# A change to a kernel

A Trainium2 kernel in Tile for eight cores. Each change is traced through the code before it is run; then its result is given, and at the end why.

## The inputs

From the reference program:

~~~python
kernel_name = 'mk_flamingo_gated_d1_seqx_r8_c419df'
~~~

The reference program's inputs, by name, type and shape, before any split over the cores:

~~~text
x: bfloat16 [8, 256, 128]
ctx_1024: bfloat16 [8, 512, 128]
g_xattn: bfloat16 [1]
g_ffn: bfloat16 [1]
L0_xattn_ln_gamma: bfloat16 [128]
L0_xattn_ln_beta: bfloat16 [128]
L0_xattn_w_q: bfloat16 [128, 1024]
L0_xattn_w_kv: bfloat16 [128, 2048]
L0_xattn_w_out: bfloat16 [1024, 128]
L0_xattn_b_out: bfloat16 [128]
L0_xattn_gate: bfloat16 [1]
L0_ffn_gate_w: bfloat16 [128, 8]
L0_ffn_w1: bfloat16 [8, 128, 512]
L0_ffn_w2: bfloat16 [8, 512, 128]
~~~

## The kernel

This version passes the check below.

~~~python
import math
from concourse import bass, mybir
from concourse.libnrt import PhysicalAddress, get_dma_mask_from_physical, logical_to_physical_core_id
_AX = ("core_a", "core_b", "hbm")
F32 = mybir.dt.float32
BF = mybir.dt.bfloat16
I32 = mybir.dt.int32
ACT = mybir.ActivationFunctionType
ALU = mybir.AluOpType
ENG = mybir.EngineType
X = mybir.AxisListType.X
def input_shard_spec():
    return {"x": (_AX, None, None), "ctx_1024": (_AX, None, None)}
def kernel(tc, ins, outs):
    nc = tc.nc
    out = outs[0]
    V, S, G, T = nc.vector, nc.scalar, nc.gpsimd, nc.tensor
    NP = 8
    CAP = 160.0
    EPS = 1e-5
    with (
        tc.manual_schedule(engines={ENG.PE, ENG.Activation, ENG.DVE}),
        tc.sbuf_pool(name="const", bufs=1) as cp,
        tc.sbuf_pool(name="work", bufs=3) as wp,
        tc.psum_pool(name="ps_j", bufs=3) as psj,
    ):
        S.preload_act_table_set("natural_log_exp_and_others")
        x_sb = cp.tile([128, 2, 128], BF, name="x_sb")
        ctx_sb = cp.tile([128, 4, 128], BF, name="ctx_sb")
        wqa = cp.tile([128, 256], BF, name="wqa")
        wqb = cp.tile([128, 768], BF, name="wqb")
        wka = cp.tile([128, 256], BF, name="wka")
        wkb = cp.tile([128, 768], BF, name="wkb")
        wv = cp.tile([128, 1024], BF, name="wv")
        wo = cp.tile([128, 8, 128], BF, name="wo")
        w1 = cp.tile([128, 8, 512], BF, name="w1")
        w2 = cp.tile([128, 8, 4, 128], BF, name="w2")
        gw = cp.tile([128, 8], BF, name="gw")
        gb = cp.tile([128, 2], BF, name="gb")
        brow = cp.tile([1, 128], BF, name="brow")
        bcol = cp.tile([128, 1], BF, name="bcol")
        gta = cp.tile([128, 2], BF, name="gta")
        gtf = cp.tile([128, 1], BF, name="gtf")
        nc.sync.dma_start(out=x_sb[:], in_=ins["x"][0].rearrange("(p q) d -> p q d", q=2))
        nc.scalar.dma_start(out=ctx_sb[:], in_=ins["ctx_1024"][0].rearrange("(p k) d -> p k d", k=4))
        nc.sync.dma_start(out=wka[:], in_=ins["L0_xattn_w_kv"][:, 0:256])
        nc.scalar.dma_start(out=gb[:, 0:1], in_=ins["L0_xattn_ln_gamma"][:].unsqueeze(1))
        nc.sync.dma_start(out=gb[:, 1:2], in_=ins["L0_xattn_ln_beta"][:].unsqueeze(1))
        nc.sync.dma_start(out=wqa[:], in_=ins["L0_xattn_w_q"][:, 0:256])
        nc.sync.dma_start(out=wv[:], in_=ins["L0_xattn_w_kv"][:, 1024:2048])
        nc.sync.dma_start(out=wkb[:], in_=ins["L0_xattn_w_kv"][:, 256:1024])
        nc.sync.dma_start(out=wqb[:], in_=ins["L0_xattn_w_q"][:, 256:1024])
        nc.sync.dma_start(out=wo[:], in_=ins["L0_xattn_w_out"].rearrange("(c p) d -> p c d", p=128))
        nc.sync.dma_start(out=bcol[:], in_=ins["L0_xattn_b_out"][:].unsqueeze(1))
        nc.sync.dma_start(out=w1[:], in_=ins["L0_ffn_w1"].rearrange("e d f -> d e f"))
        nc.sync.dma_start(out=w2[:], in_=ins["L0_ffn_w2"].rearrange("e (p c) d -> p e c d", c=4))
        ident = cp.tile([128, 128], BF, name="ident")
        tri = cp.tile([128, 128], BF, name="tri")
        ones = cp.tile([128, 256], BF, name="ones")
        onef = cp.tile([128, 1], F32, name="onef")
        gg = cp.tile([128, 18], BF, name="gg")
        warm = cp.tile([128, 512], BF, name="warm")
        wgt = cp.tile([128, 2, 8], F32, name="wgt")
        eps1 = cp.tile([128, 1], F32, name="eps1")
        eps2 = cp.tile([128, 1], F32, name="eps2")
        every = cp.tile([128, 8, 256], BF, name="every")
        allc = cp.tile([1, 8, 8], BF, name="allc")
        rmask = cp.tile([1, 8, 128], BF, name="rmask")
        vaug = cp.tile([128, 4, 16, 66], BF, name="vaug")
        V.memset(ones[:], 1.0)
        V.memset(warm[:], 0.0)
        V.memset(eps1[:], EPS)
        V.memset(eps2[:], EPS * EPS)
        V.memset(onef[:], 1.0)
        V.memset(vaug[:, :, :, 64:65], 1.0)
        V.memset(gg[:, 8:9], 1.0 / 128)
        V.memset(gg[:, 17:18], 0.0)
        G.dma_start(out=gta[:, 0:1], in_=ins["g_xattn"][:].partition_broadcast(128))
        G.dma_start(out=gta[:, 1:2], in_=ins["L0_xattn_gate"][:].partition_broadcast(128))
        G.affine_select(out=ident[:], in_=ones[:, 0:128], compare_op=ALU.is_equal, fill=0.0, base=0, pattern=[[-1, 128]], channel_multiplier=1)
        G.dma_start(out=brow[:], in_=ins["L0_xattn_b_out"][:].unsqueeze(0))
        G.dma_start(out=gw[:], in_=ins["L0_ffn_gate_w"][:, :])
        G.dma_start(out=gtf[:], in_=ins["g_ffn"][:].partition_broadcast(128))
        pid = nc.partition_id()
        tabd = nc.inline_tensor(_rank_table(), name="rank_table")
        G.dma_start(out=rmask[:], in_=tabd[bass.ds(pid, 1), :].rearrange("a (r e) -> a r e", e=128))
        def warmup(n, cols=512):
            d = psj.tile([128, 512], F32, name="wu", tag="pj")
            for i in range(n):
                T.matmul(d[:, 0:cols], ones[:, 0:128], warm[:, 0:cols], start=True, stop=True)
        warmup(5)
        ctxT = cp.tile([128, 512], BF, name="ctxT")
        tp = psj.tile([128, 4, 128], BF, name="tp", tag="pj")
        for k in range(4):
            T.transpose(tp[:, k, :], ctx_sb[:, k, :], ident[:])
        st = cp.tile([128, 2, 6], F32, name="st")
        mv = cp.tile([128, 2, 2], F32, name="mv")
        r1 = cp.tile([128, 2], F32, name="r1")
        xh = cp.tile([128, 2, 128], BF, name="xh")
        xc = cp.tile([128, 2, 128], BF, name="xc")
        for q in range(2):
            V.bn_stats(st[:, q, :], x_sb[:, q, :])
        for q in range(2):
            V.bn_aggr(mv[:, q, :], st[:, q, :])
        S.activation(r1[:], mv[:, :, 1], ACT.Ln, bias=eps2[:], scale=1.0 + EPS)
        S.activation(r1[:], r1[:], ACT.Exp, scale=-0.5)
        S.copy(ctxT[:], tp[:].rearrange("p a b -> p (a b)"))
        gbf = cp.tile([128, 2], F32, name="gbf")
        for q in range(2):
            V.tensor_scalar(xh[:, q, :], x_sb[:, q, :], mv[:, q, 0:1], r1[:, q:q + 1], op0=ALU.subtract, op1=ALU.mult)
        V.tensor_copy(gbf[:], gb[:])
        for q in range(2):
            G.tensor_scalar(xc[:, q, :], x_sb[:, q, :], mv[:, q, 0:1], None, op0=ALU.subtract)
        tga = cp.tile([128, 2], F32, name="tga")
        tgf = cp.tile([128, 1], F32, name="tgf")
        gx = cp.tile([128, 1], F32, name="gx")
        def tanh(dst, src):
            S.activation(dst[:], src[:], ACT.Exp, scale=2.0)
            S.activation(dst[:], dst[:], ACT.Ln, bias=onef[:])
            S.activation(dst[:], dst[:], ACT.Exp, scale=-1.0)
            G.tensor_scalar(dst[:], dst[:], -2.0, 1.0, op0=ALU.mult, op1=ALU.add)
        tanh(tga, gta)
        G.tensor_tensor(gx[:], tga[:, 0:1], tga[:, 1:2], op=ALU.mult)
        for q in range(2):
            ks = slice(q * 64, q * 64 + 64)
            G.affine_select(out=tri[ks].rearrange("p (a b) -> p a b", a=2), in_=ones[ks, 0:128].rearrange("p (a b) -> p a b", a=2), compare_op=ALU.is_ge, fill=0.0, base=-q, pattern=[[1, 2], [2, 64]], channel_multiplier=-2)
        G.iota(wgt[:], pattern=[[0, 2], [-1, 8]], base=8, channel_multiplier=0, allow_small_or_imprecise_dtypes=True)
        G.memset(allc[:], 0.0)
        wsa = cp.tile([128, 8, 64], F32, name="wsa")
        wsb = cp.tile([128, 8, 32], F32, name="wsb")
        woc = cp.tile([128, 8, 128], BF, name="woc")
        G.tensor_tensor(wsa[:], wo[:, :, 0:64], wo[:, :, 64:128], op=ALU.add)
        a, b, n = wsa, wsb, 32
        while n >= 1:
            G.tensor_tensor(b[:, :, 0:n], a[:, :, 0:n], a[:, :, n:2 * n], op=ALU.add)
            a, b, n = b, a, n // 2
        G.tensor_scalar(a[:, :, 0:1], a[:, :, 0:1], 1.0 / 128, None, op0=ALU.mult)
        G.tensor_tensor(woc[:], wo[:], a[:, :, 0:1].to_broadcast([128, 8, 128]), op=ALU.subtract)
        G.memset(every[:], 0.0)
        xT = cp.tile([128, 256], BF, name="xT")
        qT = cp.tile([128, NP, 256], BF, name="qT")
        kT = cp.tile([128, NP, 512], BF, name="kT")
        recall = cp.tile([128, NP, 2, 2, 1], F32, name="recall")
        aTall = cp.tile([128, NP, 2, 128], BF, name="aTall")
        x2 = cp.tile([128, 2, 128], F32, name="x2")
        xcT = cp.tile([128, 256], BF, name="xcT")
        xr = cp.tile([128, 256], BF, name="xr")
        bh = cp.tile([1, 18], BF, name="bh")
        bc = cp.tile([1, 128], BF, name="bc")
        woT = cp.tile([128, 8, 128], BF, name="woT")
        wgg = cp.tile([128, 8, 18], BF, name="wgg")
        pts, pvs, ats = {}, {}, {}
        def proj_k(p, ev=None):
            a = psj.tile([128, 512], F32, name="kq", tag="pj")
            w = wka[:, p * 128:(p + 1) * 128] if p < 2 else wkb[:, (p - 2) * 128:(p - 1) * 128]
            T.matmul(a[:], w, ctxT[:], start=True, stop=True)
            (ev or V.tensor_copy)(kT[:, p, :], a[:])
        def proj_q(p, n=2, ev=None):
            b = psj.tile([128, n, 256], F32, name="qq", tag="pj")
            for i in range(n):
                r = p + i
                w = wqa[:, r * 128:(r + 1) * 128] if r < 2 else wqb[:, (r - 2) * 128:(r - 1) * 128]
                T.matmul(b[:, i], w, xT[:], start=True, stop=True)
            (ev or V.tensor_copy)(qT[:, p:p + n, :], b[:])
        def proj_v(j, kk):
            a = psj.tile([128, 2, 4, 64], F32, name="vv", tag="pj")
            for i in range(2):
                k = kk * 2 + i
                T.matmul(a[:, i], ctxT[:, k * 128:(k + 1) * 128], wv[:, j * 256:j * 256 + 256], start=True, stop=True)
            V.tensor_scalar(vaug[:, kk * 2:kk * 2 + 2, j * 4:j * 4 + 4, 0:64], a[:], gx[:], None, op0=ALU.mult)
        with (
            tc.psum_pool(name="ps_s", bufs=2) as pss,
            tc.psum_pool(name="ps_o", bufs=1) as pso,
        ):
            opT = pso.tile([128, 256], F32, name="opT", tag="op")
            def smm(p, kh):
                sc = pss.tile([128, 2, 2, 256], F32, name="sc", tag="sc")
                for i in range(2):
                    kc = kh * 2 + i
                    for h in range(2):
                        T.matmul(sc[:, h, i, :], kT[h * 64:h * 64 + 64, p, kc * 128:(kc + 1) * 128], qT[h * 64:h * 64 + 64, p, :], start=True, stop=True)
                pts[p, kh] = sc
            def sexp(p, kh):
                pt = wp.tile([128, 2, 2, 256], BF, name="pt", tag="pt", bufs=5)
                S.activation(pt[:], pts[p, kh][:], ACT.Exp, scale=0.125)
                pts[p, kh] = pt
            def pvmm(p, kh):
                if kh == 0:
                    pvs[p] = psj.tile([128, 2, 2, 65], F32, name="pv", tag="pj")
                pv, pt = pvs[p], pts[p, kh]
                for i in range(2):
                    kc = kh * 2 + i
                    for h in range(2):
                        for q in range(2):
                            first = kh == 0 and i == 0 and h == 0 and q == 0
                            T.matmul(pv[:, q, h, :], pt[:, h, i, q * 128:(q + 1) * 128], vaug[:, kc, 2 * p + h, 0:65], start=first, stop=(kc == 3), skip_group_check=True)
            def norm(p):
                pv = pvs[p]
                V.reciprocal(recall[:, p], pv[:, :, :, 64:65])
                at = wp.tile([128, 2, 2, 64], BF, name="at", tag="at")
                V.tensor_tensor(at[:], pv[:, :, :, 0:64], recall[:, p].to_broadcast([128, 2, 2, 64]), op=ALU.mult)
                ats[p] = at
            def outp(p, copy=True):
                at = ats[p]
                ta = psj.tile([128, 2, 128], BF, name="ta", tag="pj")
                for q in range(2):
                    T.transpose(ta[:, q, :], at[:, q, :, :].rearrange("p h d -> p (h d)"), ident[:])
                if copy:
                    V.tensor_copy(aTall[:, p], ta[:])
                ats[p] = ta
            def outT(p):
                if p == 0:
                    T.matmul(opT[:], bc[:], ones[0:1, :], start=True, stop=False, skip_group_check=True)
                    for q in range(2):
                        T.matmul(opT[:].rearrange("p (h q j) -> p q h j", h=2, q=2)[:, q], xc[:, q, :], ident[:].rearrange("p (h j) -> p h j", h=2), start=False, stop=False, skip_group_check=True)
                T.matmul(opT[:], woc[:, p, :], aTall[:, p].rearrange("p a b -> p (a b)"), start=False, stop=(p == NP - 1), skip_group_check=True)
            def logits(lg, p):
                for q in range(2):
                    if p < 0:
                        T.matmul(lg[:, q, :], ones[0:1, 0:128], bh[:], start=(q == 0), stop=False, skip_group_check=True)
                        T.matmul(lg[:, q, :], xr[:, q * 128:(q + 1) * 128], gg[:], start=False, stop=False, skip_group_check=True)
                    else:
                        T.matmul(lg[:, q, :], aTall[:, p, q, :], wgg[:, p, :], start=False, stop=(p == NP - 1), skip_group_check=True)
            warmup(1)
            tx = psj.tile([128, 2, 128], BF, name="tx", tag="pj")
            for q in range(2):
                T.transpose(tx[:, q, :], xh[:, q, :], ident[:])
            V.tensor_scalar(xT[:].rearrange("p (h q j) -> p q h j", h=2, q=2), tx[:].rearrange("p q (h j) -> p q h j", h=2), gbf[:, 0:1], gbf[:, 1:2], op0=ALU.mult, op1=ALU.add)
            proj_k(0, S.copy)
            txr = pss.tile([128, 2, 128], BF, name="txr", tag="sc")
            for q in range(2):
                T.transpose(txr[:, q, :], x_sb[:, q, :], ident[:])
            S.copy(xr[:].rearrange("p (h q j) -> p q h j", h=2, q=2), txr[:].rearrange("p q (h j) -> p q h j", h=2))
            proj_q(0, 1)
            proj_k(1, None)
            smm(0, 0)
            sexp(0, 0)
            proj_v(0, 0)
            proj_q(1, 1)
            smm(0, 1)
            sexp(0, 1)
            proj_v(0, 1)
            proj_k(2)
            bf = cp.tile([1, 128], F32, name="bf")
            bg = cp.tile([1, 9], F32, name="bg")
            def small():
                bs = cp.tile([1, 1], F32, name="bs")
                V.tensor_scalar(bf[:], brow[:], gx[0:1, :], 0.0, op0=ALU.mult, op1=ALU.add, accum_out=bs[:])
                G.tensor_scalar(bs[:], bs[:], 1.0 / 128, None, op0=ALU.mult)
                G.tensor_scalar(bc[:], bf[:], bs[:], None, op0=ALU.subtract)
            def small2():
                gf = cp.tile([128, 8], F32, name="gf")
                gm = psj.tile([128, 8], F32, name="gm", tag="pj")
                T.matmul(gm[:], ones[:, 0:128], gw[:], start=True, stop=True)
                V.scalar_tensor_tensor(gf[:], gm[:], -1.0 / 128, gw[:], op0=ALU.mult, op1=ALU.add)
                G.tensor_copy(gg[:, 0:8], gf[:])
                G.tensor_tensor(gg[:, 9:17], gf[:], gg[:, 0:8], op=ALU.subtract)
            def small3():
                gm = psj.tile([1, 9], F32, name="gm", tag="pj")
                T.matmul(gm[:], bcol[:], gg[:, 0:9], start=True, stop=False)
                T.matmul(gm[:], bcol[:], gg[:, 9:18], start=False, stop=True)
                V.tensor_scalar(bg[:], gm[:], gx[0:1, :], None, op0=ALU.mult)
                G.tensor_copy(bh[:, 0:9], bg[:])
                G.tensor_tensor(bh[:, 9:18], bg[:], bh[:, 0:9], op=ALU.subtract)
            def wot(i):
                tw = psj.tile([128, 4, 128], BF, name="tw", tag="pj")
                for c in range(4):
                    T.transpose(tw[:, c, :], wo[:, i * 4 + c, :], ident[:])
                S.copy(woT[:, i * 4:i * 4 + 4, :], tw[:])
            def wog():
                wp_ = psj.tile([128, 8, 18], F32, name="wp_", tag="pj")
                for c in range(8):
                    T.matmul(wp_[:, c, :], woT[:, c, :], gg[:], start=(c == 0), stop=True, skip_group_check=True)
                wf = cp.tile([128, 8, 9], F32, name="wf")
                V.tensor_reduce(wf[:], wp_[:].rearrange("p c (h e) -> p c e h", h=2), axis=X, op=ALU.add)
                G.tensor_copy(wgg[:, :, 0:9], wf[:])
                G.tensor_tensor(wgg[:, :, 9:18], wf[:], wgg[:, :, 0:9], op=ALU.subtract)
            before = {p: [lambda p=p: proj_k(p + 2)] for p in range(1, 6)}
            after = {
                0: [small, lambda: proj_v(1, 0), lambda: proj_q(3, 1, S.copy)],
                1: [lambda: proj_v(1, 1), lambda: proj_q(4, 2, S.copy)],
                2: [small2, lambda: proj_v(2, 0)],
                3: [lambda: proj_v(2, 1), lambda: proj_q(6, 2, S.copy)],
                4: [lambda: proj_v(3, 0), lambda: wot(0)],
                5: [lambda: proj_v(3, 1), lambda: wot(1), small3],
                6: [wog, lambda: tanh(tgf, gtf)],
            }
            for p in range(NP - 1):
                smm(p + 1, 0)
                sexp(p + 1, 0)
                smm(p + 1, 1)
                if p == 0:
                    proj_q(2, 1, S.copy)
                sexp(p + 1, 1)
                if p > 0:
                    outp(p - 1)
                for f in before.get(p, []):
                    f()
                pvmm(p, 0)
                pvmm(p, 1)
                norm(p)
                for f in after.get(p, []):
                    f()
            p = NP - 1
            pvmm(p, 0)
            outp(p - 1)
            pvmm(p, 1)
            lg = psj.tile([128, 2, 18], F32, name="lg", tag="pj")
            wz = psj.tile([128, 512], F32, name="wz", tag="pj")
            def fill(n, cols):
                for i in range(n):
                    T.matmul(wz[:, 0:cols], ones[:, 0:128], warm[:, 0:cols], start=True, stop=True)
            g1 = cp.tile([128, NP * 4], F32, name="g1")
            g2 = cp.tile([128, NP * 4], F32, name="g2")
            good = cp.tile([128, 1], F32, name="good")
            ngood = cp.tile([1, 1], I32, name="ngood")
            rcf = recall[:].rearrange("p a b c d -> p (a b c d)")
            pv = pvs[p]
            V.reciprocal(recall[:, p], pv[:, :, :, 64:65])
            tas, tz = [], []
            for q in range(2):
                at = wp.tile([128, 2, 64], BF, name="at", tag="at")
                V.tensor_tensor(at[:], pv[:, q, :, 0:64], recall[:, p, q].to_broadcast([128, 2, 64]), op=ALU.mult)
                tas.append(at)
                if q == 0:
                    V.tensor_scalar(g1[:], rcf, 1e-30, None, op0=ALU.is_ge)
            V.scalar_tensor_tensor(g2[:], rcf, 1e30, g1[:], op0=ALU.is_le, op1=ALU.mult, accum_out=good[:])
            for i in range(0, 5):
                outT(i)
            for q in range(2):
                ta = pss.tile([128, 128], BF, name="ta", tag="sc")
                T.transpose(ta[:], tas[q][:].rearrange("p h d -> p (h d)"), ident[:])
                tz.append(ta)
                outT(5 + q)
            gp = psj.tile([1, 1], F32, name="gp", tag="pj")
            T.matmul(gp[:], good[:], onef[:], start=True, stop=True)
            for q in range(2):
                V.tensor_copy(aTall[:, p, q], tz[q][:])
            S.copy(ngood[:], gp[:])
            for i in range(-1, 3):
                logits(lg, i)
            outT(p)
            S.copy(xcT[:], opT[:])
            for i in range(3, NP):
                logits(lg, i)
            fill(1, 128)
            flag = nc.values_load(ngood[:], min_val=0, max_val=128 * NP * 4, skip_runtime_bounds_check_because="the value is only compared, never used as an address")
            with tc.If(flag < 128 * NP * 4):
                _exact_attention(tc, nc, cp, pss, psj, NP, qT, kT, vaug, ident, aTall)
                logits(lg, -1)
                for p in range(NP):
                    outT(p)
                    logits(lg, p)
                S.copy(xcT[:], opT[:])
        with (
            tc.psum_pool(name="ps_h", bufs=3) as psh,
            tc.psum_pool(name="ps_y", bufs=2) as psy,
        ):
            st2 = cp.tile([128, 2, 6], F32, name="st2")
            mv2 = cp.tile([128, 2, 2], F32, name="mv2")
            r2 = cp.tile([128, 2], F32, name="r2")
            lv = cp.tile([128, 2], F32, name="lv")
            lgs = cp.tile([128, 2, 9], F32, name="lgs")
            mx = cp.tile([128, 2, 1], F32, name="mx")
            ls = cp.tile([128, 2, 8], F32, name="ls")
            eq = cp.tile([128, 2, 8], F32, name="eq")
            m2 = cp.tile([128, 2, 1], F32, name="m2")
            oh = cp.tile([128, 2, 8], BF, name="oh")
            ohf = cp.tile([128, 2, 8], F32, name="ohf")
            ohw = cp.tile([128, 2, 8], F32, name="ohw")
            cnt = cp.tile([1, 8], BF, name="cnt")
            pe = cp.tile([128, 2, 8], F32, name="pe")
            pr = cp.tile([128, 2], F32, name="pr")
            rt = cp.tile([128, 2], F32, name="rt")
            rs = cp.tile([128, 2], F32, name="rs")
            lw = cp.tile([128, 2], F32, name="lw")
            ps_ = cp.tile([128, 2, 8], F32, name="ps_")
            pos = cp.tile([128, 2, 1], F32, name="pos")
            wt = cp.tile([128, 2], F32, name="wt")
            yacc = cp.tile([128, 2, 128], F32, name="yacc")
            y = cp.tile([128, 2, 128], BF, name="y")
            NS = 16
            hbs, yps, yts = {}, {}, {}
            def ffn1(s, dve=False):
                q, e = divmod(s, 8)
                h = psh.tile([128, 4, 128], F32, name="h", tag="h")
                for c in range(4):
                    T.matmul(h[:, c, :], w1[:, e, c::4], xcT[:, q * 128:(q + 1) * 128], start=True, stop=True)
                hb = wp.tile([128, 4, 128], BF, name="hb", tag="hb", bufs=6)
                if dve:
                    V.tensor_scalar_max(hb[:], h[:], 0.0)
                else:
                    S.activation(hb[:], h[:], ACT.Relu)
                hbs[s] = hb
            def ffn2(s):
                e = s % 8
                if s < 8 and s % 4 == 0:
                    yt = psy.tile([128, 4, 128], F32, name="yp", tag="yp")
                    for i in range(4):
                        yps[s + i] = yt[:, i, :]
                    yts[s // 4] = yt
                elif s in (8, 9, 12, 14):
                    yps[s] = psj.tile([128, 128], F32, name="yj", tag="pj")[:]
                elif s >= 8:
                    yps[s] = psy.tile([128, 128], F32, name="yp", tag="yp")[:]
                for c in range(4):
                    T.matmul(yps[s], hbs[s][:, c, :], w2[:, e, c, :], start=(c == 0 and (s >= 8 or s % 4 == 0)), stop=(c == 3), skip_group_check=True)
            def comb4(t):
                z = wp.tile([128, 4, 128], F32, name="z", tag="z", bufs=2)
                V.tensor_tensor(z[:], yts[t][:], ohf[:, 0, t * 4:t * 4 + 4].unsqueeze(2).to_broadcast([128, 4, 128]), op=ALU.mult)
                G.tensor_tensor(z[:, 0:2], z[:, 0:2], z[:, 2:4], op=ALU.add)
                if t == 0:
                    G.tensor_tensor(yacc[:, 0, :], z[:, 0], z[:, 1], op=ALU.add)
                else:
                    G.tensor_tensor(z[:, 0], z[:, 0], z[:, 1], op=ALU.add)
                    G.tensor_tensor(yacc[:, 0, :], z[:, 0], yacc[:, 0, :], op=ALU.add)
            def comb(s):
                e = s - 8
                dst = y[:, 1, :] if s == NS - 1 else yacc[:, 1, :]
                src = x2[:, 1, :] if s == 8 else yacc[:, 1, :]
                V.scalar_tensor_tensor(dst, yps[s], ohw[:, 1, e:e + 1], src, op0=ALU.mult, op1=ALU.add)
            ffn1(0)
            tx2 = psj.tile([128, 2, 128], BF, name="tx2", tag="pj")
            for q in range(2):
                T.transpose(tx2[:, q, :], xcT[:, q * 128:(q + 1) * 128], ident[:])
            V.tensor_reduce(lgs[:], lg[:].rearrange("p q (h e) -> p q e h", h=2), axis=X, op=ALU.add)
            V.reduce_max(mx[:], lgs[:, :, 0:8], axis=X)
            V.tensor_tensor(ls[:], lgs[:, :, 0:8], mx[:].to_broadcast([128, 2, 8]), op=ALU.subtract)
            V.scalar_tensor_tensor(eq[:], ls[:], 0.0, wgt[:], op0=ALU.is_ge, op1=ALU.mult)
            V.bn_stats(st2[:, 0, :], tx2[:, 0, :])
            V.reduce_max(m2[:], eq[:], axis=X)
            V.bn_stats(st2[:, 1, :], tx2[:, 1, :])
            V.tensor_tensor(oh[:], wgt[:], m2[:].to_broadcast([128, 2, 8]), op=ALU.is_equal)
            V.bn_aggr(mv2[:, 0, :], st2[:, 0, :])
            V.tensor_tensor(ohf[:], wgt[:], m2[:].to_broadcast([128, 2, 8]), op=ALU.is_equal)
            V.bn_aggr(mv2[:, 1, :], st2[:, 1, :])
            ffn1(1)
            ffn1(2)
            ffn2(0)
            cn = psj.tile([128, 8], F32, name="cn", tag="pj")
            for q in range(2):
                T.matmul(cn[:], ones[:, 0:128], oh[:, q, :], start=(q == 0), stop=(q == 1))
            V.tensor_copy(cnt[:], cn[0:1, :])
            for q in range(2):
                V.tensor_scalar(x2[:, q, :], tx2[:, q, :], lgs[:, q, 8:9], None, op0=ALU.add)
            with tc.collective(replica_groups=[list(range(8))], shared_outs=[allc[:]], sems=1) as cc:
                inc = cc.remote_dma_broadcast_einops(allc[:], cnt[:], remote_sem=cc.sems[0], repeat="R p c -> S p R c")
                cc.wait_inc(cc.sems[0], inc, acquire=[allc[:]])
            ffn1(3)
            ffn2(1)
            ffn1(4)
            ffn2(2)
            S.activation(lv[:], mv2[:, :, 1], ACT.Ln, bias=eps1[:])
            S.activation(r2[:], lv[:], ACT.Exp, scale=-0.5)
            G.tensor_scalar(rt[:], r2[:], tgf[:], None, op0=ALU.mult)
            ffn1(5, True)
            cu = psj.tile([128, 2, 8], F32, name="cu", tag="pj")
            for q in range(2):
                T.matmul(cu[:, q, :], tri[:], oh[:, q, :], start=(q == 0), stop=False, skip_group_check=True)
            T.matmul(cu[:, 1, :], ones[:, 0:128], oh[:, 0, :], start=False, stop=False, skip_group_check=True)
            for q in range(2):
                S.activation(pe[:, q, :], ls[:, q, :], ACT.Exp, scale=r2[:, q:q + 1], accum_out=pr[:, q:q + 1])
            ffn2(3)
            comb4(0)
            V.reciprocal(rs[:], pr[:])
            V.tensor_tensor(lw[:], rs[:], rt[:], op=ALU.mult)
            for s in range(6, NS):
                ffn1(s)
                ffn2(s - 2)
                if s == 6:
                    for r in range(8):
                        T.matmul(cu[:], rmask[:, r, :], allc[:, r, :].unsqueeze(1).to_broadcast([1, 2, 8]), start=False, stop=(r == 7), skip_group_check=True)
                    V.tensor_mul(ps_[:], cu[:], ohf[:])
                    V.reduce_sum(pos[:], ps_[:], axis=X)
                    V.scalar_tensor_tensor(wt[:], pos[:, :, 0], CAP, lw[:], op0=ALU.is_le, op1=ALU.mult)
                    V.tensor_tensor(ohw[:], ohf[:], wt[:].unsqueeze(2).to_broadcast([128, 2, 8]), op=ALU.mult)
                if s == 9:
                    comb4(1)
                if s >= 10:
                    comb(s - 2)
                if s == 13:
                    V.scalar_tensor_tensor(y[:, 0, :], yacc[:, 0, :], wt[:, 0:1], x2[:, 0, :], op0=ALU.mult, op1=ALU.add)
            for s in range(NS - 2, NS):
                ffn2(s)
                comb(s)
        with tc.collective(replica_groups=[list(range(8))], shared_outs=[every[:]], sems=2) as cc:
            for hf in range(2):
                hs = slice(hf * 64, hf * 64 + 64)
                for arm in tc.SwitchCoreId([mybir.EngineType.Pool], n=128):
                    r = arm.logical % 8
                    dst = logical_to_physical_core_id(arm.logical - r)
                    pa = PhysicalAddress.from_phys(dst)
                    mask = get_dma_mask_from_physical(int(arm) % 128, dst)
                    for q in range(2):
                        cc.remote_dma(every[hs, r, q * 128:(q + 1) * 128], y[q * 64:q * 64 + 64, hf, :], remote_sem=cc.sems[hf], pid=pa.pnc, routing_id=pa.rid, dma_engine_mask=mask)
                    if r == 0:
                        total = 0
                        for rr in range(8):
                            src = logical_to_physical_core_id(arm.logical + rr)
                            total += 2 * bin(get_dma_mask_from_physical(src, dst)).count("1")
                        cc.wait_inc(cc.sems[hf], total, acquire=[every[hs]])
                nc.sync.dma_start(out=out[:, hf * 128:(hf + 1) * 128, :].rearrange("r (p q) d -> p r (q d)", q=2), in_=every[hs])
def _exact_attention(tc, nc, cp, pss, psj, NP, qT, kT, vaug, ident, aTall):
    V, S, T = nc.vector, nc.scalar, nc.tensor
    kp = cp.tile([128, 512], BF, name="f_kp")
    qp = cp.tile([128, 256], BF, name="f_qp")
    vp = cp.tile([128, 4, 2, 66], BF, name="f_vp")
    at = cp.tile([128, 2, 2, 64], BF, name="f_at")
    mx = cp.tile([128, 1], F32, name="f_mx")
    rl = cp.tile([128, 1], F32, name="f_rl")
    pf = cp.tile([128, 4, 128], BF, name="f_pf")
    pT = cp.tile([128, 4, 128], BF, name="f_pT")
    with tc.For_i(0, NP) as i:
        V.tensor_copy(kp[:], kT[:, bass.ds(i, 1), :].rearrange("p a b -> p (a b)"))
        V.tensor_copy(qp[:], qT[:, bass.ds(i, 1), :].rearrange("p a b -> p (a b)"))
        V.tensor_copy(vp[:, :, :, 0:65], vaug[:, :, bass.ds(i * 2, 2), 0:65])
        for q in range(2):
            for h in range(2):
                hs = slice(h * 64, h * 64 + 64)
                sc = pss.tile([128, 512], F32, name="f_sc", tag="sc")
                T.matmul(sc[:], qp[hs, q * 128:(q + 1) * 128], kp[hs, :], start=True, stop=True)
                V.reduce_max(mx[:], sc[:], axis=X)
                V.tensor_scalar_mul(mx[:], mx[:], -0.125)
                S.activation(pf[:].rearrange("p a b -> p (a b)"), sc[:], ACT.Exp, bias=mx[:], scale=0.125)
                tp = pss.tile([128, 4, 128], BF, name="f_tp", tag="sc")
                for k in range(4):
                    T.transpose(tp[:, k, :], pf[:, k, :], ident[:])
                V.tensor_copy(pT[:], tp[:])
                pv = pss.tile([128, 65], F32, name="f_pv", tag="sc")
                for k in range(4):
                    T.matmul(pv[:], pT[:, k, :], vp[:, k, h, 0:65], start=(k == 0), stop=(k == 3))
                V.reciprocal(rl[:], pv[:, 64:65])
                V.tensor_scalar(at[:, q, h, :], pv[:, 0:64], rl[:], None, op0=ALU.mult)
        ta = pss.tile([128, 2, 128], BF, name="f_ta", tag="sc")
        for q in range(2):
            T.transpose(ta[:, q, :], at[:, q, :, :].rearrange("p h d -> p (h d)"), ident[:])
        V.tensor_copy(aTall[:, bass.ds(i, 1), :, :].rearrange("p a b c -> p (a b) c"), ta[:])
def _rank_table():
    import ml_dtypes
    import numpy as np
    t = np.zeros((8, 1024), ml_dtypes.bfloat16)
    for r in range(8):
        t[r, : r * 128] = 1.0
    return t
~~~

## The check

Each version is built for the chip and then run in the instruction-level simulator with its race detector on. The run must end, and the outputs must be finite and agree with the reference within bounds. A version can fail by a data race, a semaphore race, a deadlock, NaN or inf, wrong values, a read of memory that it has not written, or a refusal by the build. The simulator fills memory that was never written with NaN and refuses most reads of bytes that still belong to an earlier tile. Tile gives a tile its slot at its first write; tiles of one tag take their slots in the order in which the code first writes them, while other ready work may be reordered; a deadlock over slots is found when the kernel is built. The race detector takes semaphore waits and drains, with what follows from them, as order. Queue order serves between TensorE's matmuls and transposes, except in the row-tile case below; on another engine it does not order a compute instruction's write after an earlier compute instruction's read, whatever the distance. It also counts as data races, when nothing orders them, two engines on one PSUM bank and 32-partition quadrant, reads included; two matmuls from different row tiles of one tiling mode into one bank and quadrant; and two Pool instructions in which different Q7 cores both read or both write the same 16 partitions, the cores being counted from each operand's start partition. A wait on an engine's compute instruction covers its earlier compute instructions. Most reads of SBUF or PSUM bytes last written under another tensor's name are refused, padding included.

## Change 1, to the kernel above

~~~diff
--- before.py
+++ after.py
@@ -22,7 +22,7 @@
         tc.manual_schedule(engines={ENG.PE, ENG.Activation, ENG.DVE}),
         tc.sbuf_pool(name="const", bufs=1) as cp,
         tc.sbuf_pool(name="work", bufs=3) as wp,
-        tc.psum_pool(name="ps_j", bufs=3) as psj,
+        tc.psum_pool(name="ps_j", bufs=4) as psj,
     ):
         S.preload_act_table_set("natural_log_exp_and_others")
         x_sb = cp.tile([128, 2, 128], BF, name="x_sb")
@@ -37,7 +37,6 @@
         w2 = cp.tile([128, 8, 4, 128], BF, name="w2")
         gw = cp.tile([128, 8], BF, name="gw")
         gb = cp.tile([128, 2], BF, name="gb")
-        brow = cp.tile([1, 128], BF, name="brow")
         bcol = cp.tile([128, 1], BF, name="bcol")
         gta = cp.tile([128, 2], BF, name="gta")
         gtf = cp.tile([128, 1], BF, name="gtf")
@@ -51,7 +50,6 @@
         nc.sync.dma_start(out=wkb[:], in_=ins["L0_xattn_w_kv"][:, 256:1024])
         nc.sync.dma_start(out=wqb[:], in_=ins["L0_xattn_w_q"][:, 256:1024])
         nc.sync.dma_start(out=wo[:], in_=ins["L0_xattn_w_out"].rearrange("(c p) d -> p c d", p=128))
-        nc.sync.dma_start(out=bcol[:], in_=ins["L0_xattn_b_out"][:].unsqueeze(1))
         nc.sync.dma_start(out=w1[:], in_=ins["L0_ffn_w1"].rearrange("e d f -> d e f"))
         nc.sync.dma_start(out=w2[:], in_=ins["L0_ffn_w2"].rearrange("e (p c) d -> p e c d", c=4))
         ident = cp.tile([128, 128], BF, name="ident")
@@ -59,6 +57,11 @@
         ones = cp.tile([128, 256], BF, name="ones")
         onef = cp.tile([128, 1], F32, name="onef")
         gg = cp.tile([128, 18], BF, name="gg")
+        gxg = cp.tile([128, 18], BF, name="gxg")
+        gf = cp.tile([128, 9], F32, name="gf")
+        gfx = cp.tile([128, 9], F32, name="gfx")
+        bcc = cp.tile([128, 1], F32, name="bcc")
+        bcb = cp.tile([128, 128], BF, name="bcb")
         warm = cp.tile([128, 512], BF, name="warm")
         wgt = cp.tile([128, 2, 8], F32, name="wgt")
         eps1 = cp.tile([128, 1], F32, name="eps1")
@@ -73,12 +76,11 @@
         V.memset(eps2[:], EPS * EPS)
         V.memset(onef[:], 1.0)
         V.memset(vaug[:, :, :, 64:65], 1.0)
-        V.memset(gg[:, 8:9], 1.0 / 128)
-        V.memset(gg[:, 17:18], 0.0)
+        V.memset(gf[:, 8:9], 1.0 / 128)
         G.dma_start(out=gta[:, 0:1], in_=ins["g_xattn"][:].partition_broadcast(128))
         G.dma_start(out=gta[:, 1:2], in_=ins["L0_xattn_gate"][:].partition_broadcast(128))
         G.affine_select(out=ident[:], in_=ones[:, 0:128], compare_op=ALU.is_equal, fill=0.0, base=0, pattern=[[-1, 128]], channel_multiplier=1)
-        G.dma_start(out=brow[:], in_=ins["L0_xattn_b_out"][:].unsqueeze(0))
+        G.dma_start(out=bcol[:], in_=ins["L0_xattn_b_out"][:].unsqueeze(1))
         G.dma_start(out=gw[:], in_=ins["L0_ffn_gate_w"][:, :])
         G.dma_start(out=gtf[:], in_=ins["g_ffn"][:].partition_broadcast(128))
         pid = nc.partition_id()
@@ -145,8 +147,6 @@
         x2 = cp.tile([128, 2, 128], F32, name="x2")
         xcT = cp.tile([128, 256], BF, name="xcT")
         xr = cp.tile([128, 256], BF, name="xr")
-        bh = cp.tile([1, 18], BF, name="bh")
-        bc = cp.tile([1, 128], BF, name="bc")
         woT = cp.tile([128, 8, 128], BF, name="woT")
         wgg = cp.tile([128, 8, 18], BF, name="wgg")
         pts, pvs, ats = {}, {}, {}
@@ -170,9 +170,7 @@
             V.tensor_scalar(vaug[:, kk * 2:kk * 2 + 2, j * 4:j * 4 + 4, 0:64], a[:], gx[:], None, op0=ALU.mult)
         with (
             tc.psum_pool(name="ps_s", bufs=2) as pss,
-            tc.psum_pool(name="ps_o", bufs=1) as pso,
         ):
-            opT = pso.tile([128, 256], F32, name="opT", tag="op")
             def smm(p, kh):
                 sc = pss.tile([128, 2, 2, 256], F32, name="sc", tag="sc")
                 for i in range(2):
@@ -208,16 +206,18 @@
                 if copy:
                     V.tensor_copy(aTall[:, p], ta[:])
                 ats[p] = ta
-            def outT(p):
-                if p == 0:
-                    T.matmul(opT[:], bc[:], ones[0:1, :], start=True, stop=False, skip_group_check=True)
+            def outT(opT, p):
+                if p < 0:
                     for q in range(2):
-                        T.matmul(opT[:].rearrange("p (h q j) -> p q h j", h=2, q=2)[:, q], xc[:, q, :], ident[:].rearrange("p (h j) -> p h j", h=2), start=False, stop=False, skip_group_check=True)
-                T.matmul(opT[:], woc[:, p, :], aTall[:, p].rearrange("p a b -> p (a b)"), start=False, stop=(p == NP - 1), skip_group_check=True)
+                        T.matmul(opT[:].rearrange("p (h q j) -> p q h j", h=2, q=2)[:, q], xc[:, q, :], ident[:].rearrange("p (h j) -> p h j", h=2), start=(q == 0), stop=False, skip_group_check=True)
+                else:
+                    T.matmul(opT[:], woc[:, p, :], aTall[:, p].rearrange("p a b -> p (a b)"), start=False, stop=(p == NP - 1), skip_group_check=True)
+            def evx(opT):
+                S.activation(xcT[:], opT[:], ACT.Identity, bias=bcc[:])
             def logits(lg, p):
                 for q in range(2):
                     if p < 0:
-                        T.matmul(lg[:, q, :], ones[0:1, 0:128], bh[:], start=(q == 0), stop=False, skip_group_check=True)
+                        T.matmul(lg[:, q, :], bcb[:], gxg[:], start=(q == 0), stop=False, skip_group_check=True)
                         T.matmul(lg[:, q, :], xr[:, q * 128:(q + 1) * 128], gg[:], start=False, stop=False, skip_group_check=True)
                     else:
                         T.matmul(lg[:, q, :], aTall[:, p, q, :], wgg[:, p, :], start=False, stop=(p == NP - 1), skip_group_check=True)
@@ -241,27 +241,19 @@
             sexp(0, 1)
             proj_v(0, 1)
             proj_k(2)
-            bf = cp.tile([1, 128], F32, name="bf")
-            bg = cp.tile([1, 9], F32, name="bg")
             def small():
-                bs = cp.tile([1, 1], F32, name="bs")
-                V.tensor_scalar(bf[:], brow[:], gx[0:1, :], 0.0, op0=ALU.mult, op1=ALU.add, accum_out=bs[:])
-                G.tensor_scalar(bs[:], bs[:], 1.0 / 128, None, op0=ALU.mult)
-                G.tensor_scalar(bc[:], bf[:], bs[:], None, op0=ALU.subtract)
-            def small2():
-                gf = cp.tile([128, 8], F32, name="gf")
-                gm = psj.tile([128, 8], F32, name="gm", tag="pj")
-                T.matmul(gm[:], ones[:, 0:128], gw[:], start=True, stop=True)
-                V.scalar_tensor_tensor(gf[:], gm[:], -1.0 / 128, gw[:], op0=ALU.mult, op1=ALU.add)
-                G.tensor_copy(gg[:, 0:8], gf[:])
-                G.tensor_tensor(gg[:, 9:17], gf[:], gg[:, 0:8], op=ALU.subtract)
-            def small3():
-                gm = psj.tile([1, 9], F32, name="gm", tag="pj")
-                T.matmul(gm[:], bcol[:], gg[:, 0:9], start=True, stop=False)
-                T.matmul(gm[:], bcol[:], gg[:, 9:18], start=False, stop=True)
-                V.tensor_scalar(bg[:], gm[:], gx[0:1, :], None, op0=ALU.mult)
-                G.tensor_copy(bh[:, 0:9], bg[:])
-                G.tensor_tensor(bh[:, 9:18], bg[:], bh[:, 0:9], op=ALU.subtract)
+                gm = psj.tile([128, 9], F32, name="gm", tag="pj")
+                T.matmul(gm[:, 0:8], ones[:, 0:128], gw[:], start=True, stop=True)
+                T.matmul(gm[:, 8:9], ones[:, 0:128], bcol[:], start=True, stop=True)
+                V.scalar_tensor_tensor(gf[:, 0:8], gm[:, 0:8], -1.0 / 128, gw[:], op0=ALU.mult, op1=ALU.add)
+                V.scalar_tensor_tensor(bcc[:], gm[:, 8:9], -1.0 / 128, bcol[:], op0=ALU.mult, op1=ALU.add)
+                G.tensor_copy(gg[:, 0:9], gf[:])
+                G.tensor_tensor(gg[:, 9:18], gf[:], gg[:, 0:9], op=ALU.subtract)
+                G.tensor_scalar(gfx[:], gf[:], gx[:], None, op0=ALU.mult)
+                G.tensor_copy(gxg[:, 0:9], gfx[:])
+                G.tensor_tensor(gxg[:, 9:18], gfx[:], gxg[:, 0:9], op=ALU.subtract)
+                G.tensor_scalar(bcc[:], bcc[:], gx[:], None, op0=ALU.mult)
+                G.tensor_copy(bcb[:], bcol[:].to_broadcast([128, 128]))
             def wot(i):
                 tw = psj.tile([128, 4, 128], BF, name="tw", tag="pj")
                 for c in range(4):
@@ -277,12 +269,12 @@
                 G.tensor_tensor(wgg[:, :, 9:18], wf[:], wgg[:, :, 0:9], op=ALU.subtract)
             before = {p: [lambda p=p: proj_k(p + 2)] for p in range(1, 6)}
             after = {
-                0: [small, lambda: proj_v(1, 0), lambda: proj_q(3, 1, S.copy)],
-                1: [lambda: proj_v(1, 1), lambda: proj_q(4, 2, S.copy)],
-                2: [small2, lambda: proj_v(2, 0)],
+                0: [lambda: proj_v(1, 0), lambda: proj_q(3, 1, S.copy)],
+                1: [small, lambda: proj_v(1, 1), lambda: proj_q(4, 2, S.copy)],
+                2: [lambda: proj_v(2, 0)],
                 3: [lambda: proj_v(2, 1), lambda: proj_q(6, 2, S.copy)],
                 4: [lambda: proj_v(3, 0), lambda: wot(0)],
-                5: [lambda: proj_v(3, 1), lambda: wot(1), small3],
+                5: [lambda: proj_v(3, 1), lambda: wot(1)],
                 6: [wog, lambda: tanh(tgf, gtf)],
             }
             for p in range(NP - 1):
@@ -325,13 +317,15 @@
                 if q == 0:
                     V.tensor_scalar(g1[:], rcf, 1e-30, None, op0=ALU.is_ge)
             V.scalar_tensor_tensor(g2[:], rcf, 1e30, g1[:], op0=ALU.is_le, op1=ALU.mult, accum_out=good[:])
-            for i in range(0, 5):
-                outT(i)
+            opT = psj.tile([128, 256], F32, name="opT", tag="pj")
+            for i in range(-1, 4):
+                outT(opT, i)
             for q in range(2):
                 ta = pss.tile([128, 128], BF, name="ta", tag="sc")
                 T.transpose(ta[:], tas[q][:].rearrange("p h d -> p (h d)"), ident[:])
                 tz.append(ta)
-                outT(5 + q)
+                outT(opT, 4 + q)
+            outT(opT, 6)
             gp = psj.tile([1, 1], F32, name="gp", tag="pj")
             T.matmul(gp[:], good[:], onef[:], start=True, stop=True)
             for q in range(2):
@@ -339,22 +333,21 @@
             S.copy(ngood[:], gp[:])
             for i in range(-1, 3):
                 logits(lg, i)
-            outT(p)
-            S.copy(xcT[:], opT[:])
+            outT(opT, p)
+            evx(opT)
             for i in range(3, NP):
                 logits(lg, i)
             fill(1, 128)
             flag = nc.values_load(ngood[:], min_val=0, max_val=128 * NP * 4, skip_runtime_bounds_check_because="the value is only compared, never used as an address")
             with tc.If(flag < 128 * NP * 4):
                 _exact_attention(tc, nc, cp, pss, psj, NP, qT, kT, vaug, ident, aTall)
-                logits(lg, -1)
-                for p in range(NP):
-                    outT(p)
+                for p in range(-1, NP):
+                    outT(opT, p)
                     logits(lg, p)
-                S.copy(xcT[:], opT[:])
+                evx(opT)
         with (
             tc.psum_pool(name="ps_h", bufs=3) as psh,
-            tc.psum_pool(name="ps_y", bufs=2) as psy,
+            tc.psum_pool(name="ps_y", bufs=1) as psy,
         ):
             st2 = cp.tile([128, 2, 6], F32, name="st2")
             mv2 = cp.tile([128, 2, 2], F32, name="mv2")
@@ -395,11 +388,11 @@
             def ffn2(s):
                 e = s % 8
                 if s < 8 and s % 4 == 0:
-                    yt = psy.tile([128, 4, 128], F32, name="yp", tag="yp")
+                    yt = psj.tile([128, 4, 128], F32, name="yj", tag="pj") if s else psy.tile([128, 4, 128], F32, name="yp", tag="yp")
                     for i in range(4):
                         yps[s + i] = yt[:, i, :]
                     yts[s // 4] = yt
-                elif s in (8, 9, 12, 14):
+                elif s not in (9, 12, 15):
                     yps[s] = psj.tile([128, 128], F32, name="yj", tag="pj")[:]
                 elif s >= 8:
                     yps[s] = psy.tile([128, 128], F32, name="yp", tag="yp")[:]
~~~

### Trace

1. The diff, in order.
 - `ps_j` goes from `bufs=3` to `bufs=4`.
 - `brow` and its DMA go; the `bcol` DMA moves from the sync queue to the Pool queue.
 - New SBUF tiles are `gxg`, `gfx`, `bcc` and `bcb`; `gf` moves up from `small2` and grows to [128, 9]. The two `gg` memsets become one on `gf[:, 8:9]`. `bh` and `bc` go.
 - Pool `ps_o` goes. `opT` becomes a `pj` tile, and `outT(opT, p)` has a `p < 0` arm.
 - `evx` evacuates `opT` with `ACT.Identity, bias=bcc[:]`. `logits` uses `bcb` and `gxg`.
 - `small`, `small2` and `small3` merge into one `small`, run at `after[1]`.
 - The tail runs `outT` from -1, and the `tc.If` body follows suit.
 - `ps_y` goes from 2 to 1 buffer.
 - `ffn2` takes `yt` from `psj` for s=4, and its second test becomes `elif s not in (9, 12, 15)`.

2. PSUM space. A `pj` tile is at most 2 KiB: `[128, 512]` F32 is 2048 bytes, one bank. `sc` is 2·2·256·4 = 4096 bytes, two banks, with two buffers. The attention phase needs 4 + 4 = 8 banks, as 3 + 4 + 1 did before. The FFN phase needs 4 (`pj`) + 3 (`h`) + 1 (`yp`) = 8. This fits exactly.

3. `small`. Does the second `start=True` in the same bank spoil the first result? `gm[:, 0:8]` is complete after one matmul, and then `gm[:, 8:9]` clears written-bits over the bank. The Trainium skill's page on PSUM says that only bits are cleared, not data, and no later matmul adds to columns 0 to 7. It closes. Each `V.scalar_tensor_tensor` has one PSUM input and one SBUF input, and the Pool instructions touch only SBUF: `gf`, `gg`, `gfx`, `gxg`, `gx`, `bcc`, `bcb`, `bcol`. All of these start at partition 0 with 128 partitions, so each core keeps its own 16.

4. Writers before readers. `gf[:, 8:9]` comes from the memset and `gf[:, 0:8]` from V, before `G.tensor_copy(gg[:, 0:9], gf[:])`. `gg` columns 0:9 and 9:18 are both written at `after[1]`, ahead of `wog` at `after[6]` and of the logits. `gxg`, `bcb` and `bcc` are likewise written in `small`. `bcol` is filled by its DMA, whose dependence Tile tracks. No new name is read unwritten here.

5. Values of the bias. `bcb` repeats b along the free dim, so `lhsT.T @ gxg` gives every token the sum over d of b_d · gx · gf. That equals the old `bg`, and column 8 gives gx · mean(b). `bcc` is (b − mean b) · gx per partition d, and `opT` has d on partitions, so the activation's bias adds the term that `bc` used to add. `bias` is a [128,1] F32 operand, which is legal.

6. `outT(opT, -1)`. q=0 starts and clears the bank's bits; q=1 addresses the other strided columns with `start=False`. Is q=1 adding onto stale data? The same page says that a strided output sets bits only on the columns it addresses, so q=1 finds clear bits and overwrites. Later p add. The tail covers -1..3, then 4 and 5, then 6 and finally 7, so each p appears once.

7. `pj` slots in the tail. First writes come in the order pv7, ta6, opT, gp, lg, wz, with four slots. When `lg` is written, ta6 has been copied by V, and V has also read `pv`. `wz` can follow gp or pv. `opT` and `lg` stay live through the `tc.If`, whose tiles come from `pss`. No cycle appears.

8. `ffn2`, run by hand.
 - s=0: `s < 8 and s % 4 == 0` holds. `yt` is the `psy` tile [128, 4, 128], `yps[0..3]` are its four slices and `yts[0] = yt`. The matmuls write `yps[0]`, columns 0 to 127 of the bank.
 - s=1: the first test is false because 1 % 4 = 1. The old second test, `s in (8, 9, 12, 14)`, was false, and `s >= 8` was false, so `yps[1]` kept its slice. The new test `s not in (9, 12, 15)` is true for 1. So `yps[1] = psj.tile([128, 128], F32, name="yj", tag="pj")[:]` replaces the slice.
 - The matmul has `start=(c == 0 and (s >= 8 or s % 4 == 0))`, which is False for s=1 on all four c.

 The same happens for s=2, 3, 5, 6 and 7.

9. Do these stray tiles lock up the build? They are written by PE and read by nobody, so each can be released after its last matmul. Around s=1 the other live `pj` tiles are at most tx2 and cn, whose V reads are issued earlier in the code, since `V.tensor_copy(cnt[:], cn[0:1, :])` and the `x2` lines precede `ffn2(1)`. `cu` is added before s=3. At s=4 `yt` holds one slot until `comb4(1)` and `cu` one until `ps_`; s=5, 6 and 7 pass through the two others. No deadlock.

10. What do the stray matmuls do? The s=1 matmul goes without `start` into a bank last used by another `pj` tile. By the PSUM page it adds wherever an earlier matmul left a bit set, that is, onto an earlier tile's bytes. The result is never read afterwards by `comb4`.

11. What does `comb4(0)` read? `V.tensor_tensor(z[:], yts[t][:], ...)` reads the whole of `yts[0]`, all 512 columns. Only slice 0 was ever written under that name; slices 1, 2 and 3, which s=1..3 used to fill, have no writer. Could another line fill them? `yts[0]` is touched only through `yps[0..3]`, and `yps[1..3]` have been replaced before use. Columns 128 to 511 are therefore unwritten in this tile. The bank belonged to `pss`, whose `sc` tiles wrote it, so the bytes still belong to an earlier tile. Had they been fresh, they would be never-written. Either way the read is refused. `comb4(1)` has the same fault with slices 5 to 7.

12. Slots for s ≥ 8: 8, 10, 11, 13 and 14 go to `pj`, and 9, 12 and 15 to `yp`. Each is read by `comb(s)` one step later. The `yp` tile of s=9 waits for `comb4(0)`, which is issued earlier. No cycle.

13. Weighing. The bias rewrite, the bank total and the slot order hold. The widened `elif` catches s=1..3 and 5..7, and it does so on every schedule. The first bad access is either the non-starting matmul of s=1 adding to another tile's bytes or `comb4(0)` reading slices without a writer; both are reads of memory not written under that tile. Wrong sums would follow only if those reads were let through. The forecast is a refused read.

Verdict before the run: it reads memory that it has not written, or goes out of bounds (chance of passing: 2 in 100).

### Result

The version read memory that it had not written, or went out of bounds.

~~~text
concourse.bass_interp.WorkerFailure: Worker process crashed during simulation: 1 (exit code 1), 2 (exit code 1), 3 (exit code 1), 4 (exit code 1), 5 (exit code 1), 6 (exit code 1), 7 (exit code 1), 8 (exit code 1)
Worker 1 raised RuntimeError: Attempt to read data for psum tensor yj_945 (id: 89) accessed memory that's potentially conflicting with
- opT_677 (line 320, id: 65)
(The other workers' errors are in this exception's `raised`, and on stderr.)
~~~

## Trying a fix

Steps 8 and 10 found this: `yj_945` is a stray `pj` tile from `s not in (9, 12, 15)`, and a matmul without `start` into it reads bytes still held under `opT_677`. The repair must return steps 1 to 3 and 5 to 7 to their slices.

~~~diff
--- before.py
+++ after.py
@@ -393,5 +393,5 @@
                         yps[s + i] = yt[:, i, :]
                     yts[s // 4] = yt
-                elif s not in (9, 12, 15):
+                elif s >= 8 and s not in (9, 12, 15):
                     yps[s] = psj.tile([128, 128], F32, name="yj", tag="pj")[:]
                 elif s >= 8:
~~~

With `s >= 8` required, the slices from s=0 and s=4 survive and both `comb4` calls read written columns. The `pj` order becomes tx2, cn, cu, `yt` of s=4, then 8, 10, 11, 13, 14, and each earlier tile's last reader precedes the reuse. The single `yp` slot serves s=0, 9, 12 and 15 in turn. What remains is a fault in the bias rewrite hidden so far; its arithmetic recounts correctly, so passing is likely. Chance of passing: 90 in 100.

The patched version passed the check.

The pass confirms that, with `s >= 8` required, the build, slots and bounds hold in the check; the patched version was not run on a chip. The patch cures the fault: steps 1 to 3 and 5 to 7 write their own slices again. It gives up nothing of the change, since s=4 still takes its tile from `psj`, and it adds no order. No hunk of the change was tested alone.

## Why change 1 failed

A matmul without start adds where the written-bit is set, so it reads its destination (Trainium skill, PSUM page). Before the change, s=1..3 and 5..7 matched no branch of `ffn2` and kept slices of a tile whose bank the starting matmul of s=0 or s=4 had cleared of bits.

A chip would be harmed (not run): by the code, `comb4(0)` and `comb4(1)` would take three stale slices each, and for the tokens of q=0 those experts' results would be lost.

The trace in hindsight. Step 8 decided it by running s=1 through the widened test, and step 10 reached the access that the message fits. Step 13 left open whether that matmul or `comb4(0)` is met first. The message names a `yj` tile, while `yts[0]` is a `yp` tile, so `comb4(0)` is not the reported read. No run reported its fault, and the patched version does not have it, since its slices are filled.

One false step. Step 12: "Each is read by `comb(s)` one step later". The loop calls `ffn2(s - 2)` and `comb(s - 2)` in the same trip, from s=10 on. The pass of the patched version settles bank totals, slots and bias in the check.

To carry over. When a membership test in an if/elif chain is inverted to a `not in`, run it for the indices that used to match no branch; here s=1..3 and 5..7 relied on falling through to keep their slice of a shared accumulation tile.
